# A change to a kernel

A Trainium2 kernel in Tile. Each change is traced through the code before it is run; then its result is given, and at the end why.

## The kernel

This version passes the check below.

~~~python
from collections import deque
from contextlib import ExitStack
import concourse.bass as bass
import concourse.tile as tile
from concourse import mybir
from concourse._compat import with_exitstack
from concourse.masks import make_identity
F32 = mybir.dt.float32
BF16 = mybir.dt.bfloat16
I32 = mybir.dt.int32
AF = mybir.ActivationFunctionType
ALU = mybir.AluOpType
AX = mybir.AxisListType
PSUM = bass.MemoryType.PSUM
P = 128
HEADS = 16
HD = 16
PAD = 32
HPG = 4
NG = HEADS // HPG
ICW = 512
EPS = 1e-5
NEG = -1e30
QBLK = 32
MBITS = 3
def merge(*lists):
    items = []
    for n, units in enumerate(lists):
        for i, u in enumerate(units):
            items.append(((i + 0.5) / len(units), n, u))
    items.sort(key=lambda t: t[:2])
    return [u for _, _, u in items]
@with_exitstack
def kernel_body(
    ctx: ExitStack,
    tc: tile.TileContext,
    x: bass.AP,
    mem: bass.AP,
    wq: bass.AP,
    wkv: bass.AP,
    wout: bass.AP,
    bout: bass.AP,
    w_fc: bass.AP,
    b_fc: bass.AP,
    w_proj: bass.AP,
    b_proj: bass.AP,
    out: bass.AP,
):
    nc = tc.nc
    B, N, D = x.shape
    M = mem.shape[1]
    HID = w_fc.shape[0]
    NT = N // P
    TT = B * NT
    KC = D // P
    HC = HID // P
    scale = HD ** -0.5
    xf = x.flatten_outer_dims()
    of = out.flatten_outer_dims()
    const = ctx.enter_context(tc.tile_pool(name="const", bufs=1))
    small = ctx.enter_context(tc.tile_pool(name="small", bufs=4))
    x_all = const.tile([P, TT, D], F32, name="x_all")
    for b in range(B):
        for half in range(2):
            t0 = b * NT + half * NT // 2
            nc.sync.dma_start(
                out=x_all[:, t0 : t0 + NT // 2, :],
                in_=xf[t0 * P : (t0 + NT // 2) * P, :].rearrange("(t p) d -> p t d", p=P),
            )
    ctx_sb = const.tile([M, B, D], F32, name="ctx_sb")
    nc.scalar.dma_start(out=ctx_sb, in_=mem.rearrange("b m d -> m b d"))
    ident = const.tile([P, P], F32, name="ident")
    make_identity(nc, ident)
    identb = const.tile([P, P], BF16, name="identb")
    nc.vector.tensor_copy(identb, ident)
    mask_q = const.tile([P, P], BF16, name="mask_q")
    nc.gpsimd.memset(mask_q, 0.0)
    nc.gpsimd.affine_select(
        out=mask_q, in_=mask_q, compare_op=ALU.is_ge, fill=NEG, base=0,
        pattern=[[-1, P]], channel_multiplier=1,
    )
    mask_k = const.tile([P, P], BF16, name="mask_k")
    nc.gpsimd.memset(mask_k, 0.0)
    nc.gpsimd.affine_select(
        out=mask_k, in_=mask_k, compare_op=ALU.is_ge, fill=NEG, base=0,
        pattern=[[1, P]], channel_multiplier=-1,
    )
    ident4 = ident.rearrange("p (c r) -> p c r", r=PAD)
    onerow = const.tile([P, 1], F32, name="onerow")
    nc.vector.tensor_reduce(onerow, ident4[:, :, HD], axis=AX.X, op=ALU.add)
    pick = const.tile([P, NG, HEADS], F32, name="pick")
    nc.gpsimd.memset(pick, 0.0)
    for g in range(NG):
        nc.vector.tensor_copy(pick[:, g, g * HPG : (g + 1) * HPG], ident4[:, :, HD])
    spread = const.tile([HEADS, HEADS, PAD], F32, name="spread")
    nc.vector.tensor_copy(
        spread, ident[0:HEADS, 0:HEADS].unsqueeze(2).broadcast_to([HEADS, HEADS, PAD])
    )
    ones3 = const.tile([3, P], BF16, name="ones3")
    nc.gpsimd.memset(ones3, 1.0)
    wqp = const.tile([P, KC, HEADS, PAD], F32, name="wqp")
    wkp = const.tile([P, KC, HEADS, PAD], F32, name="wkp")
    wv = const.tile([P, KC, D], F32, name="wv")
    wop = const.tile([P, NG, D], F32, name="wop")
    nc.gpsimd.memset(wqp, 0.0)
    nc.gpsimd.memset(wkp, 0.0)
    nc.gpsimd.memset(wop, 0.0)
    for c in range(HPG):
        nc.scalar.dma_start(
            out=wop[c * PAD : c * PAD + HD, :, :],
            in_=wout.rearrange("(g c d) n -> c d g n", c=HPG, d=HD)[c],
        )
    nc.scalar.dma_start(out=wv, in_=wkv[:, D : 2 * D].rearrange("(k p) n -> p k n", p=P))
    NBIAS = 2 * D + HID
    bias3 = const.tile([3, NBIAS], BF16, name="bias3")
    with tc.tile_pool(name="load", bufs=1) as load:
        wq_sb = load.tile([P, KC, D], F32, name="wq_sb")
        nc.scalar.dma_start(out=wq_sb, in_=wq.rearrange("(k p) n -> p k n", p=P))
        wk_sb = load.tile([P, KC, D], F32, name="wk_sb")
        nc.scalar.dma_start(out=wk_sb, in_=wkv[:, 0:D].rearrange("(k p) n -> p k n", p=P))
        for k in range(KC):
            nc.gpsimd.tensor_copy(
                wqp[:, k, :, 0:HD], wq_sb[:, k, :].rearrange("p (h d) -> p h d", d=HD)
            )
            nc.gpsimd.tensor_copy(
                wkp[:, k, :, 0:HD], wk_sb[:, k, :].rearrange("p (h d) -> p h d", d=HD)
            )
        braw = load.tile([3, NBIAS], F32, name="braw")
        nc.scalar.dma_start(out=braw[:, 0:D], in_=bout.partition_broadcast(3))
        nc.scalar.dma_start(out=braw[:, D : 2 * D], in_=b_proj.partition_broadcast(3))
        nc.scalar.dma_start(out=braw[:, 2 * D :], in_=b_fc.partition_broadcast(3))
        bacc_ = load.tile([3, NBIAS], F32, name="bacc_")
        for r in range(3):
            part = load.tile([3, NBIAS], BF16, name=f"part{r}")
            nc.vector.tensor_copy(part, braw)
            if r == 0:
                nc.vector.tensor_scalar(bacc_, part, ident[0:3, 0:1], None, ALU.mult)
            else:
                nc.vector.scalar_tensor_tensor(
                    bacc_ if r < 2 else bias3, part, ident[0:3, r : r + 1], bacc_, ALU.mult, ALU.add
                )
            if r < 2:
                nc.vector.tensor_sub(braw, braw, part)
    B_OUT, B_PROJ, B_FC = 0, D, 2 * D
    wfcT = const.tile([P, KC, HID], BF16, name="wfcT")
    wprT = const.tile([P, HC, D], BF16, name="wprT")
    def stats(t, mv):
        st = small.tile([P, 6], F32, name="st")
        nc.vector.bn_stats(st, x_all[:, t, :])
        nc.vector.bn_aggr(mv[:, t, :], st)
    def inv_std(mv, rstd, t0, t1):
        n = t1 - t0
        v = small.tile([P, n], F32, name="v")
        nc.vector.tensor_scalar(v, mv[:, t0:t1, 1], EPS, None, ALU.add)
        s = small.tile([P, n], F32, name="s")
        nc.scalar.activation(s, v, AF.Sqrt)
        y = small.tile([P, n], F32, name="y")
        nc.vector.reciprocal(y, s)
        e = small.tile([P, n], F32, name="e")
        nc.vector.tensor_mul(e, y, y)
        nc.vector.tensor_mul(e, e, v)
        nc.vector.tensor_scalar(e, e, -0.5, 1.5, ALU.mult, ALU.add)
        nc.vector.tensor_mul(rstd[:, t0:t1], y, e)
    def block_quant(pool, src, n, dst):
        nb = n // QBLK
        src3 = src.rearrange("p (n k) -> p n k", k=QBLK)
        amax = small.tile([P, nb], F32, name=f"amax{n}")
        nc.vector.tensor_reduce(amax, src3, axis=AX.X, op=ALU.max, apply_absolute_value=True)
        mag = small.tile([P, nb], F32, name=f"mag{n}")
        nc.vector.tensor_scalar(
            mag.bitcast(I32), amax.bitcast(I32), 0x7F800000, 0x00400000,
            ALU.bitwise_and, ALU.bitwise_or,
        )
        nc.vector.tensor_scalar(
            mag, mag, 1.5 * 2.0 ** -126, 2.0 ** (23 - MBITS), ALU.max, ALU.mult
        )
        magb = mag.unsqueeze(2).broadcast_to([P, nb, QBLK])
        up = pool.tile([P, n], F32, name=f"up{n}")
        up3 = up.rearrange("p (n k) -> p n k", k=QBLK)
        nc.vector.tensor_tensor(up3, src3, magb, ALU.add)
        nc.gpsimd.tensor_tensor(
            dst.rearrange("p (n k) -> p n k", k=QBLK), up3, magb, ALU.subtract
        )
    mv1 = const.tile([P, TT, 2], F32, name="mv1")
    rstd1 = const.tile([P, TT], F32, name="rstd1")
    for b in range(B):
        for t in range(b * NT, (b + 1) * NT):
            stats(t, mv1)
        inv_std(mv1, rstd1, b * NT, (b + 1) * NT)
    mv2 = const.tile([P, TT, 2], F32, name="mv2")
    rstd2 = const.tile([P, TT], F32, name="rstd2")
    with ExitStack() as actx:
        ap = lambda name, bufs, **kw: actx.enter_context(tc.tile_pool(name=name, bufs=bufs, **kw))
        keep = ap("keep", 1)
        xtp = ap("xtp", 2)
        qkp = ap("qkp", 2)
        osp = ap("osp", 2)
        work = ap("work", 3)
        wst = ap("wst", 2)
        ps_st = ap("ps_st", 2, space=PSUM)
        ps_av = ap("ps_av", 1, space=PSUM)
        ps_s = ap("ps_s", 3, space=PSUM)
        NJ = NT + 1
        vaugs = [keep.tile([P, NJ, HEADS, PAD], F32, name=f"vaug{i}") for i in range(2)]
        mpads = [keep.tile([P, NT, HPG, PAD], F32, name=f"mpad{i}") for i in range(2)]
        for i in range(2):
            nc.gpsimd.memset(mpads[i], 0.0)
            nc.gpsimd.memset(vaugs[i], 0.0)
            nc.gpsimd.memset(vaugs[i][:, :, :, HD : HD + 1], 1.0)
        def s_tile(shape, dtype=F32):
            return ps_s.tile(shape, dtype, tag="s", name="s_ps")
        xT, cT, qT, kT, o_sb = {}, {}, {}, {}, {}
        def norm_unit(b, it):
            def emit():
                if it == 0:
                    xT[b] = xtp.tile([P, KC, N], F32, name="xT")
                t = b * NT + it
                xh = work.tile([P, D], F32, name="xh")
                nc.vector.tensor_scalar(
                    xh, x_all[:, t, :], mv1[:, t, 0:1], rstd1[:, t : t + 1],
                    ALU.subtract, ALU.mult,
                )
                tp = s_tile([P, KC, P])
                for k in range(KC):
                    nc.tensor.transpose(tp[:, k, :], xh[:, k * P : (k + 1) * P], ident)
                nc.scalar.copy(xT[b][:, :, it * P : (it + 1) * P], tp)
            return emit
        def mem_unit(b):
            def emit():
                cT[b] = xtp.tile([P, KC, M], F32, name="cT")
                tp = s_tile([P, KC, M])
                for k in range(KC):
                    nc.tensor.transpose(
                        tp[:, k, :], ctx_sb[:, b, k * P : (k + 1) * P], ident[0:M, 0:M]
                    )
                nc.scalar.copy(cT[b], tp)
            return emit
        def v_unit(b, jt):
            def emit():
                src, nj = (cT[b], M) if jt == NT else (xT[b][:, :, jt * P : (jt + 1) * P], P)
                vp = s_tile([P, D])
                for k in range(KC):
                    nc.tensor.matmul(
                        vp[:nj, :], src[:, k, :], wv[:, k, :], start=(k == 0), stop=(k == KC - 1)
                    )
                nc.scalar.copy(
                    vaugs[b % 2][:nj, jt, :, 0:HD],
                    vp[:nj, :].rearrange("p (h d) -> p h d", d=HD),
                )
            return emit
        def qk_unit(b, g, which, part):
            def emit():
                key = (b, g)
                if part == 0:
                    if which == "q":
                        qT[key] = qkp.tile([P, N], F32, name="qT")
                    else:
                        kT[key] = qkp.tile([P, N + M], F32, name="kT")
                w = wqp if which == "q" else wkp
                lo, n, src = (N, M, cT[b]) if part == 2 else (
                    part * ICW, ICW, xT[b][:, :, part * ICW : (part + 1) * ICW])
                pp = s_tile([P, ICW])
                for k in range(KC):
                    nc.tensor.matmul(
                        pp[:, :n],
                        w[:, k, g * HPG : (g + 1) * HPG, :].rearrange("p h d -> p (h d)"),
                        src[:, k, :],
                        start=(k == 0),
                        stop=(k == KC - 1),
                    )
                if which == "q":
                    nc.scalar.copy(qT[key][:, lo : lo + n], pp[:, :n])
                else:
                    nc.scalar.activation(
                        kT[key][:, lo : lo + n], pp[:, :n], AF.Identity, bias=onerow
                    )
            return emit
        def chunks(it):
            end = (it + 1) * P
            spans = [[lo, min(lo + ICW, end)] for lo in range(0, end, ICW)]
            if spans[-1][1] - spans[-1][0] + M <= ICW:
                mem_at = len(spans) - 1
            else:
                lo, hi = spans[-1]
                spans[-1:] = [[lo, hi - P], [hi - P, hi]]
                mem_at = len(spans) - 1
            return [(lo, hi, i == mem_at) for i, (lo, hi) in enumerate(spans)]
        mxs = {}
        def max_unit(b, g, it, ci, c):
            spans = chunks(it)
            lo, hi, with_mem = spans[ci]
            many = len(spans) > 1
            def emit():
                q, k = qT[b, g], kT[b, g]
                mpad = mpads[(b * NG + g) % 2]
                if many and ci == 0 and c == 0:
                    mxs[b, g, it] = small.tile([P, HPG, len(spans)], F32, name=f"mx{len(spans)}")
                rows = slice(c * PAD, (c + 1) * PAD)
                lhsT = q[rows, it * P : (it + 1) * P]
                w = hi - lo
                sp = s_tile([P, ICW])
                diag = hi == (it + 1) * P
                nc.tensor.matmul(
                    sp[:, 0:w], lhsT, k[rows, lo:hi], start=True, stop=not (diag or with_mem)
                )
                if with_mem:
                    nc.tensor.matmul(
                        sp[:, w : w + M], lhsT, k[rows, N : N + M], start=False, stop=not diag
                    )
                if diag:
                    nc.tensor.matmul(sp[:, w - P : w], identb, mask_q, start=False, stop=True)
                tot = w + (M if with_mem else 0)
                if many:
                    nc.vector.tensor_reduce(
                        mxs[b, g, it][:, c, ci : ci + 1], sp[:, 0:tot], axis=AX.X, op=ALU.max
                    )
                    if ci == len(spans) - 1 and c == HPG - 1:
                        nc.vector.tensor_reduce(
                            mpad[:, it, :, HD], mxs.pop((b, g, it)), axis=AX.X, op=ALU.max,
                            negate=True,
                        )
                else:
                    nc.vector.tensor_reduce(
                        mpad[:, it, c, HD : HD + 1], sp[:, 0:tot], axis=AX.X, op=ALU.max,
                        negate=True,
                    )
            return emit
        def put_max_unit(b, g, half):
            def emit():
                mpad = mpads[(b * NG + g) % 2]
                tp = s_tile([P, ICW])
                for i in range(ICW // P):
                    nc.tensor.transpose(
                        tp[:, i * P : (i + 1) * P],
                        mpad[:, half * (ICW // P) + i, :, :].rearrange("p c r -> p (c r)"),
                        ident,
                    )
                cols = qT[b, g][:, half * ICW : (half + 1) * ICW]
                nc.vector.tensor_add(cols, cols, tp)
            return emit
        def pre_units(kk):
            b, g = divmod(kk, NG)
            units = []
            if g == 0:
                units.append(mem_unit(b))
                units += [norm_unit(b, it) for it in range(NT)]
                units += [v_unit(b, jt) for jt in range(NJ)]
            units += [qk_unit(b, g, "k", p) for p in range(3)]
            units += [qk_unit(b, g, "q", p) for p in range(2)]
            half = None
            for it in range(NT):
                for ci in range(len(chunks(it))):
                    units += [max_unit(b, g, it, ci, c) for c in range(HPG)]
                if half is not None:
                    units.append(half)
                    half = None
                if it % (ICW // P) == ICW // P - 1:
                    half = put_max_unit(b, g, it // (ICW // P))
            units.append(half)
            return units
        late = deque()
        av = {}
        def score_unit(b, g, ic, n, js, pair):
            jt = js[n]
            def emit():
                q, k = qT[b, g], kT[b, g]
                if (b, g, ic, pair) == (b, 0, 0, 0) and n == 0:
                    o_sb[b] = osp.tile([P, NG, N], F32, name="o_sb")
                nj = M if jt == NT else P
                j0 = N if jt == NT else jt * P
                i0 = ic * ICW if jt == NT else max(jt * P, ic * ICW)
                off = i0 - ic * ICW
                w = ICW - off
                diag = jt != NT and jt * P >= ic * ICW
                st = ps_st.tile([P, 2, ICW], F32, name="st_ps")
                for e in range(2):
                    c = pair * 2 + e
                    rows = slice(c * PAD, (c + 1) * PAD)
                    nc.tensor.matmul(
                        st[:nj, e, :w], k[rows, j0 : j0 + nj], q[rows, i0 : i0 + w],
                        start=True, stop=not diag,
                    )
                if diag:
                    for e in range(2):
                        nc.tensor.matmul(st[:, e, 0:P], identb, mask_k, start=False, stop=True)
                pt = work.tile([P, 2, ICW], F32, name="pt")
                nc.scalar.activation(pt[:nj, :, :w], st[:nj, :, :w], AF.Exp, scale=scale)
                def times_v():
                    if n == 0 and pair == 0:
                        av[b, g, ic] = ps_av.tile([P, ICW], F32, name="av_ps")
                    acc = av[b, g, ic]
                    for e in range(2):
                        c = pair * 2 + e
                        nc.tensor.matmul(
                            acc[c * PAD : (c + 1) * PAD, off:],
                            vaugs[b % 2][:nj, jt, g * HPG + c, :],
                            pt[:nj, e, :w],
                            start=(n == 0),
                            stop=(n == len(js) - 1),
                        )
                    if n == len(js) - 1 and pair == 1:
                        nc.scalar.copy(
                            o_sb[b][:, g, ic * ICW : (ic + 1) * ICW], av.pop((b, g, ic))
                        )
                late.append(times_v)
                while len(late) > 2:
                    late.popleft()()
            return emit
        def main_units(kk):
            b, g = divmod(kk, NG)
            units = []
            for ic in range(N // ICW):
                js = list(range((ic + 1) * ICW // P)) + [NT]
                for n in range(len(js)):
                    units += [score_unit(b, g, ic, n, js, pair) for pair in range(2)]
            return units
        recips = {}
        def sums_unit(b, ic):
            def emit():
                cols = slice(ic * ICW, (ic + 1) * ICW)
                sp = s_tile([P, ICW])
                for g in range(NG):
                    nc.tensor.matmul(
                        sp[:HEADS, :], pick[:, g, :], o_sb[b][:, g, cols],
                        start=(g == 0), stop=(g == NG - 1),
                    )
                recips[b, ic] = work.tile([HEADS, ICW], F32, name="rs")
                nc.vector.reciprocal(recips[b, ic], sp[:HEADS, :])
            return emit
        def divide_unit(b, ic, g):
            def emit():
                cols = slice(ic * ICW, (ic + 1) * ICW)
                rp = s_tile([P, ICW])
                nc.tensor.matmul(
                    rp,
                    spread[:, g * HPG : (g + 1) * HPG, :].rearrange("p h r -> p (h r)"),
                    recips[b, ic],
                    start=True,
                    stop=True,
                )
                nc.vector.tensor_mul(o_sb[b][:, g, cols], o_sb[b][:, g, cols], rp)
            return emit
        def wout_unit(b, it):
            def emit():
                t = b * NT + it
                yp = s_tile([P, D])
                for g in range(NG):
                    nc.tensor.matmul(
                        yp, o_sb[b][:, g, it * P : (it + 1) * P], wop[:, g, :],
                        start=(g == 0), stop=False,
                    )
                nc.tensor.matmul(yp, ones3, bias3[:, B_OUT : B_OUT + D], start=False, stop=True)
                nc.vector.tensor_add(x_all[:, t, :], x_all[:, t, :], yp)
                stats(t, mv2)
            return emit
        def end_units(b):
            units = []
            for ic in range(N // ICW):
                units.append(sums_unit(b, ic))
            for ic in range(N // ICW):
                units += [divide_unit(b, ic, g) for g in range(NG)]
                units += [wout_unit(b, ic * ICW // P + i) for i in range(ICW // P)]
            return units
        def wfc_unit(r):
            def emit():
                w = wst.tile([P, D], F32, name="wf")
                nc.sync.dma_start(out=w, in_=w_fc[r * P : (r + 1) * P, :])
                wb = wst.tile([P, D], BF16, name="wfb")
                block_quant(wst, w, D, wb)
                tp = s_tile([P, KC, P], BF16)
                for k in range(KC):
                    nc.tensor.transpose(tp[:, k, :], wb[:, k * P : (k + 1) * P], identb)
                nc.vector.tensor_copy(wfcT[:, :, r * P : (r + 1) * P], tp)
            return emit
        def wpr_unit(r, q):
            def emit():
                w = wst.tile([P, D], F32, name="wf")
                nc.sync.dma_start(
                    out=w, in_=w_proj[r * P : (r + 1) * P, q * D : (q + 1) * D]
                )
                wb = wst.tile([P, D], BF16, name="wfb")
                block_quant(wst, w, D, wb)
                tp = s_tile([P, KC, P], BF16)
                for k in range(KC):
                    nc.tensor.transpose(tp[:, k, :], wb[:, k * P : (k + 1) * P], identb)
                nc.vector.tensor_copy(
                    wprT[:, q * KC : (q + 1) * KC, r * P : (r + 1) * P], tp
                )
            return emit
        w_units = [wfc_unit(r) for r in range(HID // P)]
        w_units += [wpr_unit(r, q) for r in range(D // P) for q in range(HID // D)]
        last = B * NG - 1
        for u in pre_units(0):
            u()
        for kk in range(last + 1):
            b, g = divmod(kk, NG)
            extra = []
            if g == 0 and b > 0:
                extra = end_units(b - 1)
            elif b == 0 and g > 0:
                n = -(-len(w_units) // (NG - 1))
                extra = w_units[(g - 1) * n : g * n]
            for u in merge(main_units(kk), pre_units(kk + 1) if kk < last else [], extra):
                u()
        while late:
            late.popleft()()
        for u in end_units(B - 1):
            u()
    inv_std(mv2, rstd2, 0, TT)
    ffn = ctx.enter_context(tc.tile_pool(name="ffn", bufs=3))
    ps_h = ctx.enter_context(tc.tile_pool(name="ps_h", bufs=2, space=PSUM))
    ps_t = ctx.enter_context(tc.tile_pool(name="ps_t", bufs=1, space=PSUM))
    ps_y = ctx.enter_context(tc.tile_pool(name="ps_y", bufs=2, space=PSUM))
    xqT, hq = {}, {}
    def in_unit(t):
        xh = ffn.tile([P, D], F32, name="xh2")
        nc.vector.tensor_scalar(
            xh, x_all[:, t, :], mv2[:, t, 0:1], rstd2[:, t : t + 1], ALU.subtract, ALU.mult
        )
        xq = ffn.tile([P, D], BF16, name="xq")
        block_quant(ffn, xh, D, xq)
        tp = ps_t.tile([P, KC, P], BF16, name="xt_ps")
        for k in range(KC):
            nc.tensor.transpose(tp[:, k, :], xq[:, k * P : (k + 1) * P], identb)
        xqT[t] = ffn.tile([P, KC, P], BF16, name="xqT")
        nc.scalar.copy(xqT[t], tp)
    def hid_unit(t):
        hp = ps_h.tile([P, HID], F32, name="h_ps")
        src = xqT.pop(t)
        for n in range(HID // ICW):
            cols = slice(n * ICW, (n + 1) * ICW)
            for k in range(KC):
                nc.tensor.matmul(
                    hp[:, cols], src[:, k, :], wfcT[:, k, cols], start=(k == 0), stop=False
                )
            nc.tensor.matmul(
                hp[:, cols], ones3, bias3[:, B_FC + n * ICW : B_FC + (n + 1) * ICW],
                start=False, stop=True,
            )
        h = ffn.tile([P, HID], F32, name="h")
        nc.scalar.activation(h, hp, AF.Gelu)
        hq[t] = ffn.tile([P, HID], BF16, name="hq")
        block_quant(ffn, h, HID, hq[t])
    def out_unit(t):
        src = hq.pop(t)
        tp = ps_t.tile([P, HC, P], BF16, name="ht_ps")
        for k in range(HC):
            nc.tensor.transpose(tp[:, k, :], src[:, k * P : (k + 1) * P], identb)
        hT = ffn.tile([P, HC, P], BF16, name="hT")
        nc.scalar.copy(hT, tp)
        yp = ps_y.tile([P, D], F32, name="y_ps")
        for k in range(HC):
            nc.tensor.matmul(yp, hT[:, k, :], wprT[:, k, :], start=(k == 0), stop=False)
        nc.tensor.matmul(yp, ones3, bias3[:, B_PROJ : B_PROJ + D], start=False, stop=True)
        y = ffn.tile([P, D], F32, name="y_sb")
        nc.vector.tensor_add(y, x_all[:, t, :], yp)
        nc.sync.dma_start(out=of[t * P : (t + 1) * P, :], in_=y)
    for t in range(TT + 2):
        if t < TT:
            in_unit(t)
        if 1 <= t <= TT:
            hid_unit(t - 1)
        if t >= 2:
            out_unit(t - 2)
_INS = [
    "x", "ctx_1024", "L0_xattn_Wq", "L0_xattn_Wkv", "L0_xattn_Wout", "L0_xattn_bout",
    "L0_ffn_w_fc", "L0_ffn_b_fc", "L0_ffn_w_proj", "L0_ffn_b_proj",
]
_OUTS = [((4, 1024, 256), "float32")]
def kernel(**inputs):
    import numpy as _np
    import concourse.bacc as _bacc
    import concourse.tile as _tile
    from concourse import mybir as _mybir
    from concourse.bass_utils import run_bass_kernel_spmd as _run
    nc = _bacc.Bacc("TRN2", target_bir_lowering=False, num_devices=1)
    arrays, args = {}, []
    for name in _INS:
        a = _np.ascontiguousarray(inputs[name])
        arrays[f"in_{name}_dram"] = a
        args.append(nc.dram_tensor(f"in_{name}_dram", a.shape, _mybir.dt.from_np(a.dtype), kind="ExternalInput").ap())
    for i, (shape, dtype) in enumerate(_OUTS):
        dt = _mybir.dt.from_np(_np.dtype(dtype))
        args.append(nc.dram_tensor(f"out_{i}_dram", shape, dt, kind="ExternalOutput").ap())
    with _tile.TileContext(nc) as tc:
        kernel_body(tc, *args)
    r = _run(nc, [arrays], core_ids=[0])
    got = tuple(r.results[0][f"out_{i}_dram"] for i in range(len(_OUTS)))
    return got[0]
~~~

## The check

Each version is built for the chip and then run in the instruction-level simulator with its race detector on. The run must end, and the outputs must be finite and agree with the reference within bounds. A version can fail by a data race, a semaphore race, a deadlock, NaN or inf, wrong values, a read of memory that it has not written, or a refusal by the build. The simulator fills memory that was never written with NaN and refuses most reads of bytes that still belong to an earlier tile. Tile gives a tile its slot at its first write; tiles of one tag take their slots in the order in which the code first writes them, while other ready work may be reordered; a deadlock over slots is found when the kernel is built.

## Change 1, to the kernel above

~~~diff
--- before.py
+++ after.py
@@ -73,21 +73,16 @@
     make_identity(nc, ident)
     identb = const.tile([P, P], BF16, name="identb")
     nc.vector.tensor_copy(identb, ident)
-    mask_q = const.tile([P, P], BF16, name="mask_q")
-    nc.gpsimd.memset(mask_q, 0.0)
+    ZW = ICW - P
+    tri = const.tile([P, ICW], F32, name="tri")
+    nc.gpsimd.memset(tri, 0.0)
     nc.gpsimd.affine_select(
-        out=mask_q, in_=mask_q, compare_op=ALU.is_ge, fill=NEG, base=0,
+        out=tri[:, ZW:], in_=tri[:, ZW:], compare_op=ALU.is_ge, fill=NEG, base=0,
         pattern=[[-1, P]], channel_multiplier=1,
     )
-    mask_k = const.tile([P, P], BF16, name="mask_k")
-    nc.gpsimd.memset(mask_k, 0.0)
-    nc.gpsimd.affine_select(
-        out=mask_k, in_=mask_k, compare_op=ALU.is_ge, fill=NEG, base=0,
-        pattern=[[1, P]], channel_multiplier=-1,
-    )
     ident4 = ident.rearrange("p (c r) -> p c r", r=PAD)
-    onerow = const.tile([P, 1], F32, name="onerow")
-    nc.vector.tensor_reduce(onerow, ident4[:, :, HD], axis=AX.X, op=ALU.add)
+    negrow = const.tile([P, 1], F32, name="negrow")
+    nc.vector.tensor_reduce(negrow, ident4[:, :, HD], axis=AX.X, op=ALU.add, negate=True)
     pick = const.tile([P, NG, HEADS], F32, name="pick")
     nc.gpsimd.memset(pick, 0.0)
     for g in range(NG):
@@ -193,27 +188,32 @@
         ap = lambda name, bufs, **kw: actx.enter_context(tc.tile_pool(name=name, bufs=bufs, **kw))
         keep = ap("keep", 1)
         xtp = ap("xtp", 2)
-        qkp = ap("qkp", 2)
-        osp = ap("osp", 2)
-        work = ap("work", 3)
+        qkp = ap("qkp", 3)
+        osp = ap("osp", 3)
+        work = ap("work", 2)
+        ptp = ap("ptp", 7)
         wst = ap("wst", 2)
         ps_st = ap("ps_st", 2, space=PSUM)
         ps_av = ap("ps_av", 1, space=PSUM)
         ps_s = ap("ps_s", 3, space=PSUM)
-        NJ = NT + 1
-        vaugs = [keep.tile([P, NJ, HEADS, PAD], F32, name=f"vaug{i}") for i in range(2)]
+        actx.enter_context(tc.manual_schedule())
+        KEYS = M + N
+        NJ = -(-KEYS // P)
+        NIC = N // ICW
+        VW = HD + 1
+        vaugs = [
+            keep.tile([P, NJ, HEADS * VW + PAD - VW], F32, name=f"vaug{i}") for i in range(2)
+        ]
         mpads = [keep.tile([P, NT, HPG, PAD], F32, name=f"mpad{i}") for i in range(2)]
         for i in range(2):
             nc.gpsimd.memset(mpads[i], 0.0)
-            nc.gpsimd.memset(vaugs[i], 0.0)
-            nc.gpsimd.memset(vaugs[i][:, :, :, HD : HD + 1], 1.0)
+            nc.gpsimd.memset(vaugs[i], 1.0)
+        junk = keep.tile([P, ICW], BF16, name="junk")
         def s_tile(shape, dtype=F32):
             return ps_s.tile(shape, dtype, tag="s", name="s_ps")
-        xT, cT, qT, kT, o_sb = {}, {}, {}, {}, {}
+        xT, qT, kT, o_sb = {}, {}, {}, {}
         def norm_unit(b, it):
             def emit():
-                if it == 0:
-                    xT[b] = xtp.tile([P, KC, N], F32, name="xT")
                 t = b * NT + it
                 xh = work.tile([P, D], F32, name="xh")
                 nc.vector.tensor_scalar(
@@ -223,28 +223,31 @@
                 tp = s_tile([P, KC, P])
                 for k in range(KC):
                     nc.tensor.transpose(tp[:, k, :], xh[:, k * P : (k + 1) * P], ident)
-                nc.scalar.copy(xT[b][:, :, it * P : (it + 1) * P], tp)
+                nc.scalar.copy(xT[b][:, :, M + it * P : M + (it + 1) * P], tp)
             return emit
         def mem_unit(b):
             def emit():
-                cT[b] = xtp.tile([P, KC, M], F32, name="cT")
+                xT[b] = xtp.tile([P, KC, KEYS], F32, name="xT")
                 tp = s_tile([P, KC, M])
                 for k in range(KC):
                     nc.tensor.transpose(
                         tp[:, k, :], ctx_sb[:, b, k * P : (k + 1) * P], ident[0:M, 0:M]
                     )
-                nc.scalar.copy(cT[b], tp)
+                nc.scalar.copy(xT[b][:, :, 0:M], tp)
             return emit
         def v_unit(b, jt):
             def emit():
-                src, nj = (cT[b], M) if jt == NT else (xT[b][:, :, jt * P : (jt + 1) * P], P)
+                nj = min(P, KEYS - jt * P)
                 vp = s_tile([P, D])
                 for k in range(KC):
                     nc.tensor.matmul(
-                        vp[:nj, :], src[:, k, :], wv[:, k, :], start=(k == 0), stop=(k == KC - 1)
+                        vp[:nj, :], xT[b][:, k, jt * P : jt * P + nj], wv[:, k, :],
+                        start=(k == 0), stop=(k == KC - 1),
                     )
                 nc.scalar.copy(
-                    vaugs[b % 2][:nj, jt, :, 0:HD],
+                    vaugs[b % 2][:nj, jt, 0 : HEADS * VW].rearrange(
+                        "p (h d) -> p h d", d=VW
+                    )[:, :, 0:HD],
                     vp[:nj, :].rearrange("p (h d) -> p h d", d=HD),
                 )
             return emit
@@ -255,16 +258,16 @@
                     if which == "q":
                         qT[key] = qkp.tile([P, N], F32, name="qT")
                     else:
-                        kT[key] = qkp.tile([P, N + M], F32, name="kT")
-                w = wqp if which == "q" else wkp
-                lo, n, src = (N, M, cT[b]) if part == 2 else (
-                    part * ICW, ICW, xT[b][:, :, part * ICW : (part + 1) * ICW])
+                        kT[key] = qkp.tile([P, KEYS], F32, name="kT")
+                w, first, total = (wqp, M, N) if which == "q" else (wkp, 0, KEYS)
+                lo = part * ICW
+                n = min(ICW, total - lo)
                 pp = s_tile([P, ICW])
                 for k in range(KC):
                     nc.tensor.matmul(
                         pp[:, :n],
                         w[:, k, g * HPG : (g + 1) * HPG, :].rearrange("p h d -> p (h d)"),
-                        src[:, k, :],
+                        xT[b][:, k, first + lo : first + lo + n],
                         start=(k == 0),
                         stop=(k == KC - 1),
                     )
@@ -272,156 +275,135 @@
                     nc.scalar.copy(qT[key][:, lo : lo + n], pp[:, :n])
                 else:
                     nc.scalar.activation(
-                        kT[key][:, lo : lo + n], pp[:, :n], AF.Identity, bias=onerow
+                        kT[key][:, lo : lo + n], pp[:, :n], AF.Identity, bias=negrow
                     )
             return emit
-        def chunks(it):
-            end = (it + 1) * P
-            spans = [[lo, min(lo + ICW, end)] for lo in range(0, end, ICW)]
-            if spans[-1][1] - spans[-1][0] + M <= ICW:
-                mem_at = len(spans) - 1
+        def batch_units(b):
+            return [mem_unit(b)] + [norm_unit(b, it) for it in range(NT)]
+        def v_units(b):
+            return [v_unit(b, jt) for jt in range(NJ)]
+        def proj_units(kk):
+            b, g = divmod(kk, NG)
+            units = [qk_unit(b, g, "k", p) for p in range(-(-KEYS // ICW))]
+            return units + [qk_unit(b, g, "q", p) for p in range(NIC)]
+        def max_pieces():
+            pieces = []
+            for it in range(NT):
+                n = M + (it + 1) * P
+                many = -(-n // ICW)
+                step = -(-n // (2 * many)) * 2
+                cuts = [min(i * step, n) for i in range(many + 1)]
+                pieces += [(it, cuts[i], cuts[i + 1], i, many) for i in range(many)]
+            return pieces
+        mxs = {}
+        def max_matmul(kk, piece, c):
+            b, g = divmod(kk, NG)
+            it, lo, hi, _, _ = piece
+            rows = slice(c * PAD, (c + 1) * PAD)
+            sp = s_tile([P, ICW])
+            nc.tensor.matmul(
+                sp[:, 0 : hi - lo], qT[b, g][rows, it * P : (it + 1) * P], kT[b, g][rows, lo:hi],
+                start=True, stop=True,
+            )
+            return sp
+        def max_reduce(kk, piece, c, sp):
+            it, lo, hi, i, many = piece
+            w = hi - lo
+            if i == 0:
+                before = -3.0e38
             else:
-                lo, hi = spans[-1]
-                spans[-1:] = [[lo, hi - P], [hi - P, hi]]
-                mem_at = len(spans) - 1
-            return [(lo, hi, i == mem_at) for i, (lo, hi) in enumerate(spans)]
-        mxs = {}
-        def max_unit(b, g, it, ci, c):
-            spans = chunks(it)
-            lo, hi, with_mem = spans[ci]
-            many = len(spans) > 1
-            def emit():
-                q, k = qT[b, g], kT[b, g]
-                mpad = mpads[(b * NG + g) % 2]
-                if many and ci == 0 and c == 0:
-                    mxs[b, g, it] = small.tile([P, HPG, len(spans)], F32, name=f"mx{len(spans)}")
-                rows = slice(c * PAD, (c + 1) * PAD)
-                lhsT = q[rows, it * P : (it + 1) * P]
-                w = hi - lo
-                sp = s_tile([P, ICW])
-                diag = hi == (it + 1) * P
-                nc.tensor.matmul(
-                    sp[:, 0:w], lhsT, k[rows, lo:hi], start=True, stop=not (diag or with_mem)
-                )
-                if with_mem:
+                before = mxs[kk, it, c][:, i - 1 : i]
+            if i == many - 1:
+                into = mpads[kk % 2][:, it, c, HD : HD + 1]
+                mask = tri[:, ICW - w : ICW]
+            else:
+                if i == 0:
+                    mxs[kk, it, c] = small.tile([P, 2], F32, name="mx", bufs=8)
+                into = mxs[kk, it, c][:, i : i + 1]
+                mask = tri[:, 0:w]
+            if i == 0 and many > 1:
+                nc.vector.tensor_reduce(into, sp[:, 0:w], axis=AX.X, op=ALU.max)
+            else:
+                nc.vector.tensor_tensor_reduce(
+                    junk[:, 0:w], sp[:, 0:w], mask, 1.0, before, ALU.add, ALU.max, into
+                )
+        def put_max(kk, half):
+            b, g = divmod(kk, NG)
+            tp = s_tile([P, ICW])
+            for i in range(ICW // P):
+                nc.tensor.transpose(
+                    tp[:, i * P : (i + 1) * P],
+                    mpads[kk % 2][:, half * (ICW // P) + i, :, :].rearrange("p c r -> p (c r)"),
+                    ident,
+                )
+            cols = qT[b, g][:, half * ICW : (half + 1) * ICW]
+            nc.vector.tensor_add(cols, cols, tp)
+        def score_pieces():
+            pieces = []
+            for ic in range(NIC):
+                for t in range(NJ):
+                    i0 = max(0, t * P - M, ic * ICW)
+                    if i0 < (ic + 1) * ICW:
+                        pieces.append((t, ic, i0, (ic + 1) * ICW))
+            return pieces
+        PIECES = score_pieces()
+        LAST = {ic: max(n for n, p in enumerate(PIECES) if p[1] == ic) for ic in range(NIC)}
+        pts, av = {}, {}
+        def score_matmul(kk, n, c, st, e):
+            b, g = divmod(kk, NG)
+            t, ic, i0, i1 = PIECES[n]
+            nj = min(P, KEYS - t * P)
+            rows = slice(c * PAD, (c + 1) * PAD)
+            nc.tensor.matmul(
+                st[:nj, e, : i1 - i0], kT[b, g][rows, t * P : t * P + nj], qT[b, g][rows, i0:i1],
+                start=True, stop=True,
+            )
+        def score_exp(kk, n, pair, st):
+            t, ic, i0, i1 = PIECES[n]
+            nj = min(P, KEYS - t * P)
+            w = i1 - i0
+            pt = ptp.tile([P, 2, ICW], F32, name="pt")
+            nc.scalar.activation(pt[:nj, :, :w], st[:nj, :, :w], AF.Exp, scale=scale)
+            base = i0 - (t * P - M)
+            behind = min(w, nj - 1 - base)
+            if behind > 0:
+                nc.gpsimd.affine_select(
+                    out=pt[:nj, :, :behind], in_=pt[:nj, :, :behind], compare_op=ALU.is_ge,
+                    fill=0.0, base=base, pattern=[[0, 2], [1, behind]], channel_multiplier=-1,
+                )
+            pts[kk, n, pair] = pt
+        def times_v(kk, n, part):
+            b, g = divmod(kk, NG)
+            t, ic, i0, i1 = PIECES[n]
+            nj = min(P, KEYS - t * P)
+            w = i1 - i0
+            cut = w // 4 * 2 if w >= ICW // 2 else w
+            lo, hi = (0, cut) if part == 0 else (cut, w)
+            if t == 0 and part == 0:
+                if g == 0:
+                    o_sb[b, ic] = osp.tile([P, NG, ICW], F32, name="o_sb")
+                av[kk, ic] = ps_av.tile([P, ICW], F32, name="av_ps")
+            acc = av[kk, ic]
+            off = i0 - ic * ICW
+            if lo < hi:
+                for c in range(HPG):
                     nc.tensor.matmul(
-                        sp[:, w : w + M], lhsT, k[rows, N : N + M], start=False, stop=not diag
+                        acc[c * PAD : (c + 1) * PAD, off + lo : off + hi],
+                        vaugs[b % 2][:nj, t, (g * HPG + c) * VW : (g * HPG + c) * VW + PAD],
+                        pts[kk, n, c // 2][:nj, c % 2, lo:hi],
+                        start=(t == 0 and part == 0),
+                        stop=(n == LAST[ic]),
+                        skip_group_check=True,
                     )
-                if diag:
-                    nc.tensor.matmul(sp[:, w - P : w], identb, mask_q, start=False, stop=True)
-                tot = w + (M if with_mem else 0)
-                if many:
-                    nc.vector.tensor_reduce(
-                        mxs[b, g, it][:, c, ci : ci + 1], sp[:, 0:tot], axis=AX.X, op=ALU.max
-                    )
-                    if ci == len(spans) - 1 and c == HPG - 1:
-                        nc.vector.tensor_reduce(
-                            mpad[:, it, :, HD], mxs.pop((b, g, it)), axis=AX.X, op=ALU.max,
-                            negate=True,
-                        )
-                else:
-                    nc.vector.tensor_reduce(
-                        mpad[:, it, c, HD : HD + 1], sp[:, 0:tot], axis=AX.X, op=ALU.max,
-                        negate=True,
-                    )
-            return emit
-        def put_max_unit(b, g, half):
-            def emit():
-                mpad = mpads[(b * NG + g) % 2]
-                tp = s_tile([P, ICW])
-                for i in range(ICW // P):
-                    nc.tensor.transpose(
-                        tp[:, i * P : (i + 1) * P],
-                        mpad[:, half * (ICW // P) + i, :, :].rearrange("p c r -> p (c r)"),
-                        ident,
-                    )
-                cols = qT[b, g][:, half * ICW : (half + 1) * ICW]
-                nc.vector.tensor_add(cols, cols, tp)
-            return emit
-        def pre_units(kk):
-            b, g = divmod(kk, NG)
-            units = []
-            if g == 0:
-                units.append(mem_unit(b))
-                units += [norm_unit(b, it) for it in range(NT)]
-                units += [v_unit(b, jt) for jt in range(NJ)]
-            units += [qk_unit(b, g, "k", p) for p in range(3)]
-            units += [qk_unit(b, g, "q", p) for p in range(2)]
-            half = None
-            for it in range(NT):
-                for ci in range(len(chunks(it))):
-                    units += [max_unit(b, g, it, ci, c) for c in range(HPG)]
-                if half is not None:
-                    units.append(half)
-                    half = None
-                if it % (ICW // P) == ICW // P - 1:
-                    half = put_max_unit(b, g, it // (ICW // P))
-            units.append(half)
-            return units
-        late = deque()
-        av = {}
-        def score_unit(b, g, ic, n, js, pair):
-            jt = js[n]
-            def emit():
-                q, k = qT[b, g], kT[b, g]
-                if (b, g, ic, pair) == (b, 0, 0, 0) and n == 0:
-                    o_sb[b] = osp.tile([P, NG, N], F32, name="o_sb")
-                nj = M if jt == NT else P
-                j0 = N if jt == NT else jt * P
-                i0 = ic * ICW if jt == NT else max(jt * P, ic * ICW)
-                off = i0 - ic * ICW
-                w = ICW - off
-                diag = jt != NT and jt * P >= ic * ICW
-                st = ps_st.tile([P, 2, ICW], F32, name="st_ps")
-                for e in range(2):
-                    c = pair * 2 + e
-                    rows = slice(c * PAD, (c + 1) * PAD)
-                    nc.tensor.matmul(
-                        st[:nj, e, :w], k[rows, j0 : j0 + nj], q[rows, i0 : i0 + w],
-                        start=True, stop=not diag,
-                    )
-                if diag:
-                    for e in range(2):
-                        nc.tensor.matmul(st[:, e, 0:P], identb, mask_k, start=False, stop=True)
-                pt = work.tile([P, 2, ICW], F32, name="pt")
-                nc.scalar.activation(pt[:nj, :, :w], st[:nj, :, :w], AF.Exp, scale=scale)
-                def times_v():
-                    if n == 0 and pair == 0:
-                        av[b, g, ic] = ps_av.tile([P, ICW], F32, name="av_ps")
-                    acc = av[b, g, ic]
-                    for e in range(2):
-                        c = pair * 2 + e
-                        nc.tensor.matmul(
-                            acc[c * PAD : (c + 1) * PAD, off:],
-                            vaugs[b % 2][:nj, jt, g * HPG + c, :],
-                            pt[:nj, e, :w],
-                            start=(n == 0),
-                            stop=(n == len(js) - 1),
-                        )
-                    if n == len(js) - 1 and pair == 1:
-                        nc.scalar.copy(
-                            o_sb[b][:, g, ic * ICW : (ic + 1) * ICW], av.pop((b, g, ic))
-                        )
-                late.append(times_v)
-                while len(late) > 2:
-                    late.popleft()()
-            return emit
-        def main_units(kk):
-            b, g = divmod(kk, NG)
-            units = []
-            for ic in range(N // ICW):
-                js = list(range((ic + 1) * ICW // P)) + [NT]
-                for n in range(len(js)):
-                    units += [score_unit(b, g, ic, n, js, pair) for pair in range(2)]
-            return units
+            if n == LAST[ic] and part == 1:
+                nc.scalar.copy(o_sb[b, ic][:, g, :], av.pop((kk, ic)))
         recips = {}
         def sums_unit(b, ic):
             def emit():
-                cols = slice(ic * ICW, (ic + 1) * ICW)
                 sp = s_tile([P, ICW])
                 for g in range(NG):
                     nc.tensor.matmul(
-                        sp[:HEADS, :], pick[:, g, :], o_sb[b][:, g, cols],
+                        sp[:HEADS, :], pick[:, g, :], o_sb[b, ic][:, g, :],
                         start=(g == 0), stop=(g == NG - 1),
                     )
                 recips[b, ic] = work.tile([HEADS, ICW], F32, name="rs")
@@ -429,7 +411,6 @@
             return emit
         def divide_unit(b, ic, g):
             def emit():
-                cols = slice(ic * ICW, (ic + 1) * ICW)
                 rp = s_tile([P, ICW])
                 nc.tensor.matmul(
                     rp,
@@ -438,7 +419,7 @@
                     start=True,
                     stop=True,
                 )
-                nc.vector.tensor_mul(o_sb[b][:, g, cols], o_sb[b][:, g, cols], rp)
+                nc.vector.tensor_mul(o_sb[b, ic][:, g, :], o_sb[b, ic][:, g, :], rp)
             return emit
         def wout_unit(b, it):
             def emit():
@@ -446,7 +427,8 @@
                 yp = s_tile([P, D])
                 for g in range(NG):
                     nc.tensor.matmul(
-                        yp, o_sb[b][:, g, it * P : (it + 1) * P], wop[:, g, :],
+                        yp, o_sb[b, it * P // ICW][:, g, it * P % ICW : it * P % ICW + P],
+                        wop[:, g, :],
                         start=(g == 0), stop=False,
                     )
                 nc.tensor.matmul(yp, ones3, bias3[:, B_OUT : B_OUT + D], start=False, stop=True)
@@ -455,55 +437,106 @@
             return emit
         def end_units(b):
             units = []
-            for ic in range(N // ICW):
+            for ic in range(NIC):
                 units.append(sums_unit(b, ic))
-            for ic in range(N // ICW):
+            for ic in range(NIC):
                 units += [divide_unit(b, ic, g) for g in range(NG)]
                 units += [wout_unit(b, ic * ICW // P + i) for i in range(ICW // P)]
             return units
-        def wfc_unit(r):
+        def weight_unit(src, into):
             def emit():
                 w = wst.tile([P, D], F32, name="wf")
-                nc.sync.dma_start(out=w, in_=w_fc[r * P : (r + 1) * P, :])
+                nc.sync.dma_start(out=w, in_=src)
                 wb = wst.tile([P, D], BF16, name="wfb")
                 block_quant(wst, w, D, wb)
                 tp = s_tile([P, KC, P], BF16)
                 for k in range(KC):
                     nc.tensor.transpose(tp[:, k, :], wb[:, k * P : (k + 1) * P], identb)
-                nc.vector.tensor_copy(wfcT[:, :, r * P : (r + 1) * P], tp)
-            return emit
-        def wpr_unit(r, q):
-            def emit():
-                w = wst.tile([P, D], F32, name="wf")
-                nc.sync.dma_start(
-                    out=w, in_=w_proj[r * P : (r + 1) * P, q * D : (q + 1) * D]
-                )
-                wb = wst.tile([P, D], BF16, name="wfb")
-                block_quant(wst, w, D, wb)
-                tp = s_tile([P, KC, P], BF16)
-                for k in range(KC):
-                    nc.tensor.transpose(tp[:, k, :], wb[:, k * P : (k + 1) * P], identb)
-                nc.vector.tensor_copy(
-                    wprT[:, q * KC : (q + 1) * KC, r * P : (r + 1) * P], tp
-                )
-            return emit
-        w_units = [wfc_unit(r) for r in range(HID // P)]
-        w_units += [wpr_unit(r, q) for r in range(D // P) for q in range(HID // D)]
+                nc.scalar.copy(into, tp)
+            return emit
+        w_units = [
+            weight_unit(w_fc[r * P : (r + 1) * P, :], wfcT[:, :, r * P : (r + 1) * P])
+            for r in range(HID // P)
+        ]
+        w_units += [
+            weight_unit(
+                w_proj[r * P : (r + 1) * P, q * D : (q + 1) * D],
+                wprT[:, q * KC : (q + 1) * KC, r * P : (r + 1) * P],
+            )
+            for r in range(D // P) for q in range(HID // D)
+        ]
+        MAXP = max_pieces()
+        assert len(MAXP) == len(PIECES)
+        STEPS = len(PIECES)
+        HALF_AT = max(n for n, p in enumerate(MAXP) if p[0] < ICW // P)
+        LAG = 2
+        late = deque()
+        def half_step(kk, n, pair):
+            other = 1 - pair
+            tops, st = [], None
+            has_max, has_main = kk + 1 < B * NG, kk >= 0
+            if has_main:
+                st = ps_st.tile([P, 2, ICW], F32, name="st_ps")
+            for e in range(2):
+                if has_max:
+                    tops.append(max_matmul(kk + 1, MAXP[n], pair * 2 + e))
+                if has_main:
+                    score_matmul(kk, n, other * 2 + e, st, e)
+            for e, sp in enumerate(tops):
+                max_reduce(kk + 1, MAXP[n], pair * 2 + e, sp)
+            if has_main:
+                score_exp(kk, n, other, st)
+        def run(kk, extras):
+            todo = deque(extras)
+            spots = 2 * STEPS
+            share = 0.0
+            for n in range(STEPS):
+                for pair in range(2):
+                    half_step(kk, n, pair)
+                    if len(late) > LAG - 1:
+                        k2, n2 = late[0]
+                        times_v(k2, n2, pair)
+                        if pair:
+                            late.popleft()
+                    if n == 1 and pair == 0 and kk >= 0:
+                        put_max(kk, 1)
+                    if n == HALF_AT + 2 and pair == 0 and kk + 1 < B * NG:
+                        put_max(kk + 1, 0)
+                    share += len(extras) / spots
+                    while todo and len(extras) - len(todo) < share - 1e-6:
+                        todo.popleft()()
+                if kk >= 0:
+                    late.append((kk, n))
+            while todo:
+                todo.popleft()()
         last = B * NG - 1
-        for u in pre_units(0):
+        for u in batch_units(0) + proj_units(0):
             u()
+        run(-1, v_units(0) + proj_units(1))
         for kk in range(last + 1):
             b, g = divmod(kk, NG)
-            extra = []
+            extras = []
+            if b + 1 < B:
+                units = batch_units(b + 1)
+                if g == 0:
+                    extras += units[:5]
+                elif g == 1:
+                    extras += units[5:]
+                else:
+                    vs = v_units(b + 1)
+                    extras += vs[:5] if g == 2 else vs[5:]
             if g == 0 and b > 0:
-                extra = end_units(b - 1)
-            elif b == 0 and g > 0:
-                n = -(-len(w_units) // (NG - 1))
-                extra = w_units[(g - 1) * n : g * n]
-            for u in merge(main_units(kk), pre_units(kk + 1) if kk < last else [], extra):
-                u()
+                extras += end_units(b - 1)
+            if b == 0:
+                n = -(-len(w_units) // NG)
+                extras += w_units[g * n : (g + 1) * n]
+            if kk + 2 <= last:
+                extras += proj_units(kk + 2)
+            run(kk, extras)
         while late:
-            late.popleft()()
+            k2, n2 = late.popleft()
+            times_v(k2, n2, 0)
+            times_v(k2, n2, 1)
         for u in end_units(B - 1):
             u()
     inv_std(mv2, rstd2, 0, TT)
~~~

### Trace

1. The diff, hunk by hunk.
- `mask_q`/`mask_k` go; `tri` [128,512] F32 arrives. `onerow` becomes `negrow`.
- Pools: `qkp` 3, `osp` 3, `work` 2, `ptp` 7 new, `manual_schedule()` entered. `vaugs` is packed to 17 columns a head, `junk` is new.
- `xT` holds memory tokens first, then the sequence. `norm_unit`, `mem_unit`, `v_unit` and `qk_unit` are reindexed.
- Max work becomes `max_matmul`/`max_reduce` with `tri` through `tensor_tensor_reduce`; tag `mx`, bufs 8.
- Scores become `PIECES`, with `affine_select` on `pt`; `times_v` is split in two column parts.
- `o_sb` is now one tile per (b, ic). `sums_unit`, `divide_unit` and `wout_unit` follow.
- The driver becomes `run(kk, extras)` with `late`, `LAG = 2`, and a share counter that spreads extras over 28 half steps.

2. Piece counts. M is not printed, but it sits on partitions, so M is at most 128. `max_pieces`: rows 0 to 2 give 1 each, rows 3 to 6 give 2 each, row 7 gives 3: 14. `score_pieces`: ic 0 takes t = 0..4 (t = 4 starts at 512-M), ic 1 takes t = 0..8: 14. The assert holds; `LAST` is {0: 4, 1: 13}; `HALF_AT` is 4.

3. Does the mask in `max_reduce` cover the right columns? The last piece takes `tri[:, ICW - w : ICW]`, whose last 128 columns are causal and line up with the diagonal block. The middle piece of row 7 takes `tri[:, 0:w]`; w is at most 384 for M = 128, exactly the zero width `ZW`. First pieces of several end before the diagonal. `mx` column 0 is written by `tensor_reduce` before it is read; column 1 is written only by the row 7 middle piece and then read. One input is PSUM and one is SBUF, which the Trainium skill's PSUM page permits (at most one PSUM tensor input for VectorE). No defect here.

4. Sign: `mpads` now hold +max, and row 16 of k is -1 through `negrow`, so the product subtracts the max. `put_max(kk+1, 0)` comes at n = 6, after n = 4 finished rows 0..3. `put_max(kk, 1)` comes at n = 1 of run kk, before piece 5, the first that reads q columns 512 and up.

5. PSUM flags in `times_v`. At t = 0, w = 512 and `cut` = 256. Part 0 carries start on columns 0:256 for each 32-partition quadrant. Part 1 has start False on 256:512. The Trainium skill's PSUM page says first_mm clears the bits of the whole bank on the quadrants written, so part 1 finds clear bits and overwrites. Later t accumulate on written columns. For t = 4 in ic 0, w = M is below 256, part 1 is empty, and the copy still runs under `part == 1`. Sound.

6. `vaugs` windows: head h reads columns 17h to 17h+32; head 15 ends at 287, the row length. Everything was set to 1.0, so rows 17..31 of `acc` are finite extras, met by zeros in `wop` and `pick`. `pt` columns outside the triangle are zeroed by `affine_select` on SBUF, where GpSimd may write.

7. Slots in program order. `qkp`: run kk touches kk, kk+1 and writes kk+2, whose slot was kk-1's, finished in run kk-1. `xtp`: `xT[b+1]` opens in run (b,0); `xT[b-1]` was last read at g = 1 of batch b-1. `ps_s`: two live per half step, three slots. `ptp`: two tiles per step, lag two steps, at most six live. Banks 4 + 1 + 3 = 8. No cycle shows.

8. Space, taking M = 128 and HID = 1024 (the ffn PSUM tiles fit that). const about 68640 bytes, keep 29888, `xtp` 18432, `qkp` 26112, `osp` 24576, `work` 6144, `ptp` 28672, `wst` 5120, small about 3700 with the later tags: about 211300 against about 212800. It fits narrowly.

9. Is `o_sb[b, ic]` complete before `sums_unit` reads it? The g = 3 column of `o_sb[b, 1]` is written by `nc.scalar.copy(o_sb[b, ic][:, g, :], av.pop((kk, ic)))` in `times_v(kk, 13, 1)`. At the end of a run `late` holds (kk,12) and (kk,13). In the next run, n = 0 issues piece 12, and n = 1 pair 1 issues the copy of piece 13.

10. So the sums must come after n = 1 pair 1 in run (b+1, 0). For kk = 4: extras are `units[:5]`, 18 end units, 5 projections: 28, one per half step. The sums sit at indices 5 and 6, so they are issued at n = 2 pair 1 and n = 3 pair 0. Good. kk = 8 has the same list.

11. For kk = 12, b = 3: `if b + 1 < B` is false, so the five leading units are missing. Extras are `end_units(2)` (18) plus `proj_units(14)` (5): 23. The share per half step is 23/28 = 0.82. At n = 0 pair 0, 0 < 0.82 pops `sums_unit(2, 0)`; its g = 3 data was copied in run 11. At n = 0 pair 1 the share is 1.64 and 1 < 1.64 pops `sums_unit(2, 1)`.

12. At that moment only `times_v(11, 12, 0)` and `times_v(11, 12, 1)` have been issued. `sums_unit(2, 1)` loops g = 0..3 and reads `o_sb[2, 1][:, 3, :]`, which no instruction has written under that tile. The copy follows one step later, so the dependency tracker sees a write after a read, never a read after a write. Tile follows the traced order for dependencies, so nothing repairs it.

13. What are those bytes? `osp` has three slots; `o_sb[2, 1]` is the sixth tile, so its slot was used earlier by another batch's tile. Columns g = 0..2 were rewritten, the g = 3 part was not: it still holds an earlier tile's data, and the simulator refuses that read. Had the read been allowed, the sums of group 3 would be stale and batch 2's second half wrong.

14. Remaining: the final `end_units(3)` runs after `late` is drained, so it is whole. Weights at b = 0 are 16 units in four lots of 4, complete. The semantics of `manual_schedule` and of `skip_group_check` are not printed; they are not counted as faults.

15. Weighing: masks, flags, slots and space close. The early `sums_unit(2, 1)` in run 12 is certain on any schedule, because the trace order itself puts the read before the write. A builder refusal of an unseen interface is only possible. The forecast is a refused read of another tile's bytes.

Verdict before the run: it reads memory that it has not written, or goes out of bounds (chance of passing: 4 in 100).

### Result

The version read memory that it had not written, or went out of bounds.

~~~text
RuntimeError: Attempt to read data for sbuf tensor o_sb_5364 (id: 667) accessed memory that's potentially conflicting with
  - o_sb_2999 (line 384, id: 419)
~~~

## Trying a fix

Steps 11 to 13 found it: `sums_unit(2, 1)` in run 12 reads the g = 3 part before its copy. Tensor `o_sb_5364` is likely that tile, and `o_sb_2999` the slot's earlier tile. The sums must follow n = 1, pair 1; placing the projections first supplies that.

~~~diff
--- before.py
+++ after.py
@@ -526,6 +526,4 @@
                     vs = v_units(b + 1)
                     extras += vs[:5] if g == 2 else vs[5:]
-            if g == 0 and b > 0:
-                extras += end_units(b - 1)
             if b == 0:
                 n = -(-len(w_units) // NG)
@@ -533,4 +531,6 @@
             if kk + 2 <= last:
                 extras += proj_units(kk + 2)
+            if g == 0 and b > 0:
+                extras += end_units(b - 1)
             run(kk, extras)
         while late:
~~~

In run 12 the five projections now lead, and 23/28 per half step puts the two sums at n = 3, pairs 0 and 1, after the copy at n = 1, pair 1. In runs 4 and 8 they come later still. The projections take slots of group kk - 1, already finished, and no tile is added. All end units still finish before `o_sb[b + 1, 1]` is first written. Wrong values hidden by the refused read remain the main risk, a small one. Chance of passing: 90 in 100.

The patched version passed the check.

The pass confirms that the five projections put `sums_unit(2, 1)` behind the copy. It was not run on a chip. The patch cures the fault and gives up only the earlier start of the end units. "The sums must follow n = 1, pair 1" is too wide: only `sums_unit(b, 1)` must follow the copy there, since `o_sb[b, 0]` is finished in the run before. The order still rests on the list's length.

## Why change 1 failed

The check's rule decides it: most reads of bytes that still belong to an earlier tile are refused, this matmul's among them, and a copy later in code order cannot serve that read.

Before the change, `merge` placed the 18 end units by their own list's length. `sums_unit(b, 1)` fell at 1.5/18, behind the second score unit at 1.5/28, which issued the last copy.

A chip would be harmed (not run): by the code, stale sums would give wrong reciprocals for group 3.

The trace in hindsight. The forecast was right. Step 11 decided it, with the missing five leading units at kk = 12; step 9 places the copy, and step 10 shows why kk = 4 and kk = 8 escape. Step 10's "the sums must come after n = 1 pair 1" is too wide: it holds for `sums_unit(b, 1)` alone, as step 11 shows for `sums_unit(2, 0)`.

Step 8 takes M = 128 and HID = 1024, neither printed, and step 14's 16 weight units rest on the same HID. The result, with the pass of the patched version, settles the doubt of steps 14 and 15 that the build might refuse `manual_schedule` or `skip_group_check`, and whether step 8's narrow space sum fits.

To carry over. Where side work is spread by a share of a list's length and results are finished by a lagged queue, recount the issue position of each reader in every run that issues it, from the units ahead of it and the length of that run's list, and compare it with the step that drains the last write.
